# A change to a kernel

A Trainium2 kernel in Tile for eight cores. Each change is traced through the code before it is run; then its result is given, and at the end why.

## The inputs

From the reference program:

~~~python
kernel_name = 'mk_vit_tower_d1_tok_img768_r4_e5d518'
~~~

The reference program's inputs, by name, type and shape, before any split over the cores:

~~~text
x: bfloat16 [16, 2, 128, 128]
L0_tok_proj_w: bfloat16 [192, 512]
L0_tok_proj_b: bfloat16 [192]
L0_tok_pos_emb: bfloat16 [1, 64, 192]
L0_attn_in_proj_w: bfloat16 [768, 192]
L0_attn_conv_w: bfloat16 [384, 1, 4]
L0_attn_conv_b: bfloat16 [384]
L0_attn_x_proj_w: bfloat16 [80, 384]
L0_attn_dt_proj_w: bfloat16 [384, 48]
L0_attn_dt_proj_b: bfloat16 [384]
L0_attn_A_log: bfloat16 [384, 16]
L0_attn_D: bfloat16 [384]
L0_attn_out_proj_w: bfloat16 [192, 384]
L0_attn_alpha: bfloat16 [384]
L0_attn_feature_gating: bfloat16 [384]
L0_ffn_gate_w: bfloat16 [8, 192]
L0_ffn_w1: bfloat16 [8, 512, 192]
L0_ffn_w2: bfloat16 [8, 192, 512]
L0_ffn_w3: bfloat16 [8, 512, 192]
L0_ffn_ws1: bfloat16 [512, 192]
L0_ffn_ws2: bfloat16 [192, 512]
L0_ffn_ws3: bfloat16 [512, 192]
~~~

## The kernel

This version passes the check below.

~~~python
import concourse.bass as bass
import concourse.tile as tile
from concourse import mybir
from concourse.masks import make_identity
BF = mybir.dt.bfloat16
F32 = mybir.dt.float32
U32 = mybir.dt.uint32
ALU = mybir.AluOpType
AF = mybir.ActivationFunctionType
D = 192
I = 384
NS = 16
R = 48
T = 64
TOK = 128
HID = 512
E = 8
EPS = 1e-5
def input_shard_spec():
    return {"x": (("core_a", "core_b", "hbm"), None, None, None)}
def _windows(src2d, rows):
    return [src2d[0:rows, 0:128], src2d[0:rows, 64:192]]
def kernel(tc, ins, outs):
    nc = tc.nc
    x = ins["x"]
    proj_w, proj_b, pos = ins["L0_tok_proj_w"], ins["L0_tok_proj_b"], ins["L0_tok_pos_emb"]
    in_proj_w, conv_w, conv_b = ins["L0_attn_in_proj_w"], ins["L0_attn_conv_w"], ins["L0_attn_conv_b"]
    x_proj_w, dt_proj_w, dt_proj_b = ins["L0_attn_x_proj_w"], ins["L0_attn_dt_proj_w"], ins["L0_attn_dt_proj_b"]
    A_log, Dp, out_proj_w = ins["L0_attn_A_log"], ins["L0_attn_D"], ins["L0_attn_out_proj_w"]
    alpha, fg = ins["L0_attn_alpha"], ins["L0_attn_feature_gating"]
    gate_w = ins["L0_ffn_gate_w"]
    w1, w2, w3 = ins["L0_ffn_w1"], ins["L0_ffn_w2"], ins["L0_ffn_w3"]
    ws1, ws2, ws3 = ins["L0_ffn_ws1"], ins["L0_ffn_ws2"], ins["L0_ffn_ws3"]
    out = outs[0]
    with (
        tc.sbuf_pool(name="const", bufs=1) as cp,
        tc.sbuf_pool(name="work", bufs=1) as wp,
        tc.sbuf_pool(name="rot", bufs=3) as rp,
        tc.psum_pool(name="psA", bufs=3) as pbig,
        tc.psum_pool(name="psB", bufs=2) as pgen,
    ):
        def big(name):
            return pbig.tile([128, 2, 512], F32, name=name, tag="big")
        def gen(name, shape, dt=F32):
            return pgen.tile(shape, dt, name=name, tag="gen")
        xs = wp.tile([64, 8, 8, 16], BF, name="xs")
        nc.sync.dma_start(out=xs[:].rearrange("r p w q -> r (p w q)"), in_=x[:, :, :, :].rearrange("b c h w -> (b c h w)").rearrange("(r f) -> r f", f=1024))
        projT = cp.tile([128, 4, D], BF, name="projT")
        nc.sync.dma_start_transpose(out=projT[:], in_=proj_w[:, :])
        inT = cp.tile([128, 2, 2 * I], BF, name="inT")
        for j, win in enumerate(_windows(in_proj_w, 2 * I)):
            nc.sync.dma_start_transpose(out=inT[:, j:j + 1, :], in_=win)
        posb = cp.tile([65, D], BF, name="posb")
        nc.gpsimd.dma_start(out=posb[0:64, :], in_=pos[0])
        nc.gpsimd.dma_start(out=posb[64:65, :], in_=proj_b[None, :])
        def chan(src, name, extra=None):
            shape = [128, 3] + ([extra] if extra else [])
            t = cp.tile(shape, BF, name=name)
            if extra:
                nc.scalar.dma_start(out=t[:], in_=src.rearrange("(c p) k -> p c k", p=128))
            else:
                nc.gpsimd.dma_start(out=t[:], in_=src.rearrange("(c p) -> p c", p=128))
            return t
        cw_s = chan(conv_w[:, 0, :], "cw_s", 4)
        alog_s = chan(A_log[:, :], "alog_s", NS)
        dtw_s = chan(dt_proj_w[:, :], "dtw_s", R)
        xpn = cp.tile([R, I], BF, name="xpn")
        nc.scalar.dma_start(out=xpn[:], in_=x_proj_w[0:R, :])
        cb_s = chan(conv_b[:], "cb_s")
        dtb_s = chan(dt_proj_b[:], "dtb_s")
        al_s = chan(alpha[:], "al_s")
        d_s = chan(Dp[:], "d_s")
        fg_s = chan(fg[:], "fg_s")
        gw_s = cp.tile([E, D], BF, name="gw_s")
        nc.gpsimd.dma_start(out=gw_s[:], in_=gate_w[:, :])
        xpT = cp.tile([128, 3, R + 2 * NS], BF, name="xpT")
        nc.sync.dma_start_transpose(out=xpT[:], in_=x_proj_w[:, :])
        outT = cp.tile([128, 3, D], BF, name="outT")
        nc.sync.dma_start_transpose(out=outT[:], in_=out_proj_w[:, :])
        def load_pair(a_t, srcs):
            for j in range(2):
                nc.sync.dma_start_transpose(out=a_t[:, j:j + 1, :], in_=srcs[j])
        w1T, w3T, w2T = [], [], []
        sT1 = cp.tile([128, 2, HID], BF, name="sT1")
        load_pair(sT1, _windows(ws1, HID))
        sT3 = cp.tile([128, 2, HID], BF, name="sT3")
        load_pair(sT3, _windows(ws3, HID))
        sT2 = cp.tile([128, 4, D], BF, name="sT2")
        nc.sync.dma_start_transpose(out=sT2[:], in_=ws2[:, :])
        G = 2
        w1f = w1.rearrange("e h d -> (e h) d")
        w3f = w3.rearrange("e h d -> (e h) d")
        w2f = w2.rearrange("e d h -> (e d) h")
        for g in range(E // G):
            t1 = cp.tile([128, 2, G * HID], BF, name=f"t1_{g}")
            t3 = cp.tile([128, 2, G * HID], BF, name=f"t3_{g}")
            t2 = cp.tile([128, 4, G * D], BF, name=f"t2_{g}")
            load_pair(t1, _windows(w1f[g * G * HID:(g + 1) * G * HID], G * HID))
            load_pair(t3, _windows(w3f[g * G * HID:(g + 1) * G * HID], G * HID))
            nc.sync.dma_start_transpose(out=t2[:], in_=w2f[g * G * D:(g + 1) * G * D])
            for i in range(G):
                w1T.append(t1[:, :, i * HID:(i + 1) * HID])
                w3T.append(t3[:, :, i * HID:(i + 1) * HID])
                w2T.append(t2[:, :, i * D:(i + 1) * D])
        w1T.append(sT1[:]); w3T.append(sT3[:]); w2T.append(sT2[:])
        ident = cp.tile([128, 128], BF, name="ident")
        make_identity(nc, ident[:])
        sel = cp.tile([65, 128], BF, name="sel")
        nc.vector.memset(sel[:], 1.0)
        nc.vector.tensor_copy(out=sel[0:64, 0:64], in_=ident[0:64, 0:64])
        nc.vector.tensor_copy(out=sel[0:64, 64:128], in_=ident[0:64, 0:64])
        csel = cp.tile([NS, NS, 128], BF, name="csel")
        nc.vector.tensor_copy(out=csel[:], in_=ident[0:NS, 0:NS].unsqueeze(2).to_broadcast([NS, NS, 128]))
        iota_i = cp.tile([128, E], mybir.dt.int32, name="iota_i")
        nc.gpsimd.iota(iota_i[:], pattern=[[1, E]], base=0, channel_multiplier=0)
        iota_f = cp.tile([128, E], F32, name="iota_f")
        nc.gpsimd.tensor_copy(out=iota_f[:], in_=iota_i[:])
        xpad = [wp.tile([128, 3, 2, T + 3], BF, name="hidpad")]
        hidpad = xpad[0]
        nc.vector.memset(hidpad[:, :, :, 0:3], 0.0)
        dA_t = []
        for i in range(3):
            t = wp.tile([128, 2 * 8, T], F32, name=f"dA{i}")
            nc.gpsimd.memset(t[:, :, 0:1], 0.0)
            dA_t.append(t)
        Aex = cp.tile([128, 3, NS], F32, name="Aex")
        nc.scalar.activation(out=Aex[:], in_=alog_s[:], func=AF.Exp)
        Adiag = cp.tile([128, 3, NS, 128], BF, name="Adiag")
        for c in range(3):
            for n in range(NS):
                eng = nc.vector if c == 0 else nc.gpsimd
                eng.tensor_scalar(out=Adiag[:, c, n, :], in0=ident[:], scalar1=Aex[:, c, n:n + 1], scalar2=None, op0=ALU.mult)
        cw_f = cp.tile([128, 3, 4], F32, name="cw_f")
        nc.vector.tensor_copy(out=cw_f[:], in_=cw_s[:])
        d_f = cp.tile([128, 3], F32, name="d_f")
        nc.vector.tensor_copy(out=d_f[:], in_=d_s[:])
        Cwd = cp.tile([128, 3, 4, 128], BF, name="Cwd")
        Dd = cp.tile([128, 3, 128], BF, name="Dd")
        for c in range(3):
            for k in range(4):
                nc.vector.tensor_scalar(out=Cwd[:, c, k, :], in0=ident[:], scalar1=cw_f[:, c, k:k + 1], scalar2=None, op0=ALU.mult)
            nc.vector.tensor_scalar(out=Dd[:, c, :], in0=ident[:], scalar1=d_f[:, c:c + 1], scalar2=None, op0=ALU.mult)
        mhalf = cp.tile([128, 1], F32, name="mhalf")
        nc.vector.memset(mhalf[:], -0.5)
        xr = wp.tile([64, 8, 8, 16], BF, name="xr")
        nc.vector.tensor_copy(out=xr[:, 0:4].rearrange("r w p q -> r p w q"), in_=xs[:, :, 0:4, :])
        nc.scalar.copy(out=xr[:, 4:8].rearrange("r w p q -> r p w q"), in_=xs[:, :, 4:8, :])
        PTp = gen("PTp", [128, 8, 64], BF)
        for w in range(8):
            nc.tensor.transpose(PTp[:, w, :], xr[:, w].rearrange("r p q -> r (p q)"), ident[0:64, 0:64])
        PT = wp.tile([128, 4, 128], BF, name="PT")
        for j in range(2):
            for h in range(2):
                o = PT[:, 2 * j + h, :].rearrange("f (g w) -> f g w", w=4)
                i_ = PTp[:, j::2, h::2].rearrange("f w g -> f g w")
                if j:
                    nc.scalar.copy(out=o, in_=i_)
                else:
                    nc.vector.tensor_copy(out=o, in_=i_)
        h0p = gen("h0p", [128, D])
        nc.tensor.matmul(h0p[:], lhsT=sel[:], rhs=posb[:], start=True, stop=False)
        for k in range(4):
            nc.tensor.matmul(h0p[:], lhsT=PT[:, k, :], rhs=projT[:, k, :], start=False, stop=(k == 3))
        h0 = wp.tile([128, D], F32, name="h0")
        nc.scalar.copy(out=h0[:], in_=h0p[:])
        def layernorm(src, dst, nm):
            st = wp.tile([128, 6], F32, name="st" + nm)
            nc.vector.bn_stats(out=st[:], in_=src)
            mv = wp.tile([128, 2], F32, name="mv" + nm)
            nc.vector.bn_aggr(out=mv[:], in_=st[:])
            rs = wp.tile([128, 1], F32, name="rs" + nm)
            ve = wp.tile([128, 1], F32, name="ve" + nm)
            nc.vector.tensor_scalar(out=ve[:], in0=mv[:, 1:2], scalar1=EPS, scalar2=None, op0=ALU.add)
            nc.gpsimd.tensor_tensor(out=rs[:], in0=ve[:], in1=mhalf[:], op=ALU.pow)
            nc.vector.tensor_scalar(out=dst, in0=src, scalar1=mv[:, 0:1], scalar2=rs[:], op0=ALU.subtract, op1=ALU.mult)
        def transpose_x(xn, nm):
            p = gen("xTp" + nm, [128, 2, 128], BF)
            nc.tensor.transpose(p[:, 0, :], xn[:, 0:128], ident[:])
            nc.tensor.transpose(p[:, 1, :], xn[:, 64:192], ident[:])
            s = wp.tile([128, 2, 128], BF, name="xT" + nm)
            nc.vector.memset(s[0:64, 1, :], 0.0)
            nc.vector.tensor_copy(out=s[:, 0, :], in_=p[:, 0, :])
            nc.vector.tensor_copy(out=s[64:128, 1, :], in_=p[64:128, 1, :])
            return s
        xn = wp.tile([128, D], BF, name="xn")
        layernorm(h0p[:], xn[:], "1")
        xT = transpose_x(xn, "1")
        hidp = gen("hidp", [128, 3, 128])
        for c in range(3):
            nc.tensor.matmul(hidp[:, c, :], lhsT=inT[:, 0, c * 128:(c + 1) * 128], rhs=xT[:, 0, :], start=True, stop=False)
            nc.tensor.matmul(hidp[:, c, :], lhsT=inT[:, 1, c * 128:(c + 1) * 128], rhs=xT[:, 1, :], start=False, stop=True)
        for c in range(3):
            o = hidpad[:, c, :, 3:3 + T]
            i_ = hidp[:, c, :].rearrange("p (b t) -> p b t", b=2)
            if c == 1:
                nc.vector.tensor_copy(out=o, in_=i_)
            else:
                nc.scalar.copy(out=o, in_=i_)
        convp = gen("convp", [128, 3, 2, T])
        hB = wp.tile([128, 3, 128], BF, name="hB")
        for c in range(3):
            for k in range(4):
                nc.tensor.matmul(convp[:, c, :, :], lhsT=Cwd[:, c, k, :], rhs=hidpad[:, c, :, k:k + T], start=(k == 0), stop=(k == 3))
        for c in range(3):
            nc.scalar.activation(out=hB[:, c, :], in_=convp[:, c].rearrange("p b t -> p (b t)"), func=AF.Silu, bias=cb_s[:, c:c + 1])
        gatep = gen("gatep", [128, 3, 128])
        for c in range(3):
            cc = 3 + c
            nc.tensor.matmul(gatep[:, c, :], lhsT=inT[:, 0, cc * 128:(cc + 1) * 128], rhs=xT[:, 0, :], start=True, stop=False)
            nc.tensor.matmul(gatep[:, c, :], lhsT=inT[:, 1, cc * 128:(cc + 1) * 128], rhs=xT[:, 1, :], start=False, stop=True)
        sg = wp.tile([128, 3, 2, T], BF, name="sg")
        nc.scalar.activation(out=sg[:].rearrange("p c b t -> p c (b t)"), in_=gatep[:], func=AF.Silu)
        nc.gpsimd.tensor_tensor(out=sg[:, :, :, T - 1], in0=sg[:, :, :, T - 1], in1=fg_s[:].unsqueeze(2).to_broadcast([128, 3, 2]), op=ALU.mult)
        dwp = gen("dwp", [R, 3, 128], BF)
        for c in range(3):
            nc.tensor.transpose(dwp[:, c, :], dtw_s[:, c, :], ident[:])
        dwT = cp.tile([R, I], BF, name="dwT")
        nc.scalar.copy(out=dwT[:], in_=dwp[:].rearrange("r c i -> r (c i)"))
        Mdt = cp.tile([128, 3, I], BF, name="Mdt")
        for c in range(3):
            mp = gen("mp", [128, I])
            nc.tensor.matmul(mp[:], lhsT=xpn[:, c * 128:(c + 1) * 128], rhs=dwT[:], start=True, stop=True)
            nc.scalar.copy(out=Mdt[:, c, :], in_=mp[:])
        gwp = gen("gwp", [128, 2, E], BF)
        nc.tensor.transpose(gwp[:, 0, :], gw_s[:, 0:128], ident[0:E, 0:E])
        nc.tensor.transpose(gwp[:, 1, :], gw_s[:, 64:192], ident[0:E, 0:E])
        gwT = cp.tile([128, 2, E], BF, name="gwT")
        nc.scalar.copy(out=gwT[:], in_=gwp[:])
        dtp = gen("dtp", [128, 3, 128])
        for c in range(3):
            for k in range(3):
                nc.tensor.matmul(dtp[:, c, :], lhsT=Mdt[:, k, c * 128:(c + 1) * 128], rhs=hB[:, k, :], start=(k == 0), stop=(k == 2))
        dt = wp.tile([128, 3, 2, T], BF, name="dt")
        for c in range(3):
            nc.scalar.activation(out=dt[:, c].rearrange("p b t -> p (b t)"), in_=dtp[:, c, :], func=AF.Softplus, bias=dtb_s[:, c:c + 1])
        nc.vector.tensor_tensor(out=dt[:, :, :, T - 1], in0=dt[:, :, :, T - 1], in1=al_s[:].unsqueeze(2).to_broadcast([128, 3, 2]), op=ALU.mult)
        u = wp.tile([128, 3, 128], BF, name="u")
        nc.vector.tensor_tensor(out=u[:], in0=dt[:].rearrange("p c b t -> p c (b t)"), in1=hB[:], op=ALU.mult)
        bp = gen("bp", [128, NS])
        for k in range(3):
            nc.tensor.matmul(bp[:], lhsT=hB[:, k, :], rhs=xpT[:, k, R:R + NS], start=(k == 0), stop=(k == 2))
        b_s = wp.tile([128, NS], F32, name="b_s")
        nc.vector.tensor_copy(out=b_s[:], in_=bp[:])
        Bd = wp.tile([128, NS, 128], BF, name="Bd")
        for n in range(NS):
            nc.vector.tensor_scalar(out=Bd[:, n, :], in0=ident[:], scalar1=b_s[:, n:n + 1], scalar2=None, op0=ALU.mult)
        up = gen("up", [128, 3, 128], BF)
        for c in range(3):
            nc.tensor.transpose(up[:, c, :], u[:, c, :], ident[:])
        uT = wp.tile([128, 3, 128], BF, name="uT")
        nc.vector.tensor_copy(out=uT[:], in_=up[:])
        cpp = gen("cpp", [NS, 128])
        for k in range(3):
            nc.tensor.matmul(cpp[:], lhsT=xpT[:, k, R + NS:R + 2 * NS], rhs=hB[:, k, :], start=(k == 0), stop=(k == 2))
        c_s = wp.tile([NS, 128], BF, name="c_s")
        nc.scalar.copy(out=c_s[:], in_=cpp[:])
        Cb = wp.tile([128, NS, 128], BF, name="Cb")
        def emit_C(h):
            t = big("Cp")
            for n in range(8):
                nc.tensor.matmul(t[:, n // 4, (n % 4) * 128:(n % 4 + 1) * 128], lhsT=csel[:, h * 8 + n, :], rhs=c_s[:], start=True, stop=True)
            nc.scalar.copy(out=Cb[:, h * 8:(h + 1) * 8, :].rearrange("p n t -> p (n t)"), in_=t[:].rearrange("p a b -> p (a b)"))
        yB = wp.tile([128, 3, 128], BF, name="yB")
        for c in range(3):
            yp = gen("yp", [128, 128])
            nc.tensor.matmul(yp[:], lhsT=Dd[:, c, :], rhs=hB[:, c, :], start=True, stop=False)
            for h in range(2):
                zt = big("zt")
                for n in range(8):
                    nc.tensor.matmul(zt[:, n // 4, (n % 4) * 128:(n % 4 + 1) * 128], lhsT=Adiag[:, c, h * 8 + n, :],
                                     rhs=dt[:, c].rearrange("p b t -> p (b t)"), start=True, stop=True)
                dA = dA_t[(c * 2 + h) % 3]
                nc.scalar.activation(out=dA[:, :, 1:T], in_=zt[:].rearrange("p a (m t) -> p (a m) t", t=T)[:, :, 1:T], func=AF.Exp, scale=-1.0)
                db = big("db")
                for a in range(2):
                    nc.tensor.matmul(db[:, a, :], lhsT=uT[:, c, :], rhs=Bd[:, h * 8 + a * 4:h * 8 + a * 4 + 4, :].rearrange("p n t -> p (n t)"), start=True, stop=True)
                S = rp.tile([128, 8 * 128], BF, name="S")
                nc.vector.tensor_tensor_scan(out=S[:], data0=dA[:].rearrange("p m t -> p (m t)"), data1=db[:].rearrange("p a b -> p (a b)"),
                                             initial=0.0, op0=ALU.mult, op1=ALU.add)
                if c == 0:
                    emit_C(h)
                pr = rp.tile([128, 8, 128], BF, name="pr")
                eng = nc.gpsimd if (c * 2 + h) in (0, 2) else nc.vector
                eng.tensor_tensor(out=pr[:], in0=S[:].rearrange("p (n t) -> p n t", t=128), in1=Cb[:, h * 8:(h + 1) * 8, :], op=ALU.mult)
                for n in range(8):
                    nc.tensor.matmul(yp[:], lhsT=ident[:], rhs=pr[:, n, :], start=False, stop=(h == 1 and n == 7))
            nc.vector.tensor_tensor(out=yB[:, c, :], in0=yp[:], in1=sg[:, c].rearrange("p b t -> p (b t)"), op=ALU.mult)
        op_ = gen("op_", [128, D])
        for c in range(3):
            nc.tensor.matmul(op_[:], lhsT=yB[:, c, :], rhs=outT[:, c, :], start=(c == 0), stop=(c == 2))
        h2 = wp.tile([128, D], F32, name="h2")
        nc.vector.tensor_tensor(out=h2[:], in0=op_[:], in1=h0[:], op=ALU.add)
        xn2 = wp.tile([128, D], BF, name="xn2")
        layernorm(h2[:], xn2[:], "2")
        x2T = transpose_x(xn2, "2")
        lgp = gen("lgp", [128, E])
        nc.tensor.matmul(lgp[:], lhsT=x2T[:, 0, :], rhs=gwT[:, 0, :], start=True, stop=False)
        nc.tensor.matmul(lgp[:], lhsT=x2T[:, 1, :], rhs=gwT[:, 1, :], start=False, stop=True)
        lg = wp.tile([128, E], F32, name="lg")
        nc.vector.tensor_copy(out=lg[:], in_=lgp[:])
        m8 = wp.tile([128, 8], F32, name="m8")
        nc.vector.max(out=m8[:], in_=lg[:])
        ix = wp.tile([128, 8], U32, name="ix")
        nc.vector.max_index(out=ix[:], in_max=m8[:], in_values=lg[:])
        ixf = wp.tile([128, 2], F32, name="ixf")
        nc.vector.tensor_copy(out=ixf[:], in_=ix[:, 0:2])
        ms = wp.tile([128, 8], F32, name="ms")
        nc.vector.tensor_scalar(out=ms[:], in0=m8[:], scalar1=m8[:, 0:1], scalar2=None, op0=ALU.subtract)
        e8 = wp.tile([128, 8], F32, name="e8")
        zs = wp.tile([128, 1], F32, name="zs")
        nc.scalar.activation(out=e8[:], in_=ms[:], func=AF.Exp, accum_out=zs[:])
        s2 = wp.tile([128, 1], F32, name="s2")
        nc.vector.tensor_tensor(out=s2[:], in0=e8[:, 0:1], in1=e8[:, 1:2], op=ALU.add)
        den = wp.tile([128, 1], F32, name="den")
        nc.vector.scalar_tensor_tensor(out=den[:], in0=zs[:], scalar=1e-20, in1=s2[:], op0=ALU.mult, op1=ALU.add)
        rec = wp.tile([128, 1], F32, name="rec")
        nc.vector.reciprocal(out=rec[:], in_=den[:])
        wt = wp.tile([128, 2], F32, name="wt")
        nc.vector.tensor_scalar(out=wt[:], in0=e8[:, 0:2], scalar1=rec[:], scalar2=None, op0=ALU.mult)
        q0 = wp.tile([128, E], F32, name="q0")
        nc.vector.tensor_scalar(out=q0[:], in0=iota_f[:], scalar1=ixf[:, 0:1], scalar2=wt[:, 0:1], op0=ALU.is_equal, op1=ALU.mult)
        q1 = wp.tile([128, E], F32, name="q1")
        nc.vector.tensor_scalar(out=q1[:], in0=iota_f[:], scalar1=ixf[:, 1:2], scalar2=wt[:, 1:2], op0=ALU.is_equal, op1=ALU.mult)
        cwt = wp.tile([128, E], F32, name="cwt")
        nc.vector.tensor_tensor(out=cwt[:], in0=q0[:], in1=q1[:], op=ALU.add)
        acc = wp.tile([128, D], F32, name="acc")
        mine = wp.tile([128, D], BF, name="mine")
        order = [8] + list(range(8))
        prev = h2
        for oi, e in enumerate(order):
            ab = big("ab")
            for m in range(4):
                ms_ = slice(m * 128, (m + 1) * 128)
                nc.tensor.matmul(ab[:, 0, ms_], lhsT=w1T[e][:, 0, ms_], rhs=x2T[:, 0, :], start=True, stop=False)
                nc.tensor.matmul(ab[:, 0, ms_], lhsT=w1T[e][:, 1, ms_], rhs=x2T[:, 1, :], start=False, stop=True)
            for m in range(4):
                ms_ = slice(m * 128, (m + 1) * 128)
                nc.tensor.matmul(ab[:, 1, ms_], lhsT=w3T[e][:, 0, ms_], rhs=x2T[:, 0, :], start=True, stop=False)
                nc.tensor.matmul(ab[:, 1, ms_], lhsT=w3T[e][:, 1, ms_], rhs=x2T[:, 1, :], start=False, stop=True)
            sl = rp.tile([128, HID], BF, name="sl")
            nc.scalar.activation(out=sl[:], in_=ab[:, 0, :], func=AF.Silu)
            hh = rp.tile([128, HID], BF, name="hh")
            nc.vector.tensor_tensor(out=hh[:], in0=ab[:, 1, :], in1=sl[:], op=ALU.mult)
            yp2 = gen("yp2", [128, D])
            for m in range(4):
                nc.tensor.matmul(yp2[:], lhsT=hh[:, m * 128:(m + 1) * 128], rhs=w2T[e][:, m, :], start=(m == 0), stop=(m == 3))
            dst = mine if oi == 8 else acc
            if e == 8:
                nc.vector.tensor_tensor(out=dst[:], in0=yp2[:], in1=prev[:], op=ALU.add)
            else:
                nc.vector.scalar_tensor_tensor(out=dst[:], in0=yp2[:], scalar=cwt[:, e:e + 1], in1=prev[:], op0=ALU.mult, op1=ALU.add)
            prev = dst
        every = wp.tile([128, 8, D], BF, name="every")
        with tc.collective(replica_groups=[list(range(8))], shared_outs=[every[:]], sems=1) as cc:
            (recv,) = cc.sems
            inc = cc.remote_dma_broadcast_einops(every[:], mine[:], remote_sem=recv, repeat="R p f -> S p R f")
            cc.wait_inc(recv, inc, acquire=[every[:]])
        of = out.rearrange("b n d -> (b n) d").rearrange("(r p) d -> p r d", p=128)
        nc.sync.dma_start(out=of, in_=every[:])
~~~

## The check

Each version is built for the chip and then run in the instruction-level simulator with its race detector on. The run must end, and the outputs must be finite and agree with the reference within bounds. A version can fail by a data race, a semaphore race, a deadlock, NaN or inf, wrong values, a read of memory that it has not written, or a refusal by the build. The simulator fills memory that was never written with NaN and refuses most reads of bytes that still belong to an earlier tile. Tile gives a tile its slot at its first write; tiles of one tag take their slots in the order in which the code first writes them, while other ready work may be reordered; a deadlock over slots is found when the kernel is built.

## Change 1, to the kernel above

~~~diff
--- before.py
+++ after.py
@@ -45,36 +45,38 @@
             return pgen.tile(shape, dt, name=name, tag="gen")
         xs = wp.tile([64, 8, 8, 16], BF, name="xs")
         nc.sync.dma_start(out=xs[:].rearrange("r p w q -> r (p w q)"), in_=x[:, :, :, :].rearrange("b c h w -> (b c h w)").rearrange("(r f) -> r f", f=1024))
+        alog_s = cp.tile([128, 3, NS], BF, name="alog_s")
+        nc.scalar.dma_start(out=alog_s[:], in_=A_log.rearrange("(c p) k -> p c k", p=128))
+        cw_s = cp.tile([128, 3, 4], BF, name="cw_s")
+        nc.scalar.dma_start(out=cw_s[:], in_=conv_w[:, 0, :].rearrange("(c p) k -> p c k", p=128))
+        nc.scalar.preload_act_table_set("natural_log_exp_and_others")
+        ident = cp.tile([128, 128], BF, name="ident")
+        make_identity(nc, ident[:])
+        posb = cp.tile([65, D], BF, name="posb")
+        nc.gpsimd.dma_start(out=posb[0:64, :], in_=pos[0])
+        nc.gpsimd.dma_start(out=posb[64:65, :], in_=proj_b[None, :])
         projT = cp.tile([128, 4, D], BF, name="projT")
         nc.sync.dma_start_transpose(out=projT[:], in_=proj_w[:, :])
         inT = cp.tile([128, 2, 2 * I], BF, name="inT")
         for j, win in enumerate(_windows(in_proj_w, 2 * I)):
             nc.sync.dma_start_transpose(out=inT[:, j:j + 1, :], in_=win)
-        posb = cp.tile([65, D], BF, name="posb")
-        nc.gpsimd.dma_start(out=posb[0:64, :], in_=pos[0])
-        nc.gpsimd.dma_start(out=posb[64:65, :], in_=proj_b[None, :])
-        def chan(src, name, extra=None):
-            shape = [128, 3] + ([extra] if extra else [])
-            t = cp.tile(shape, BF, name=name)
-            if extra:
-                nc.scalar.dma_start(out=t[:], in_=src.rearrange("(c p) k -> p c k", p=128))
-            else:
-                nc.gpsimd.dma_start(out=t[:], in_=src.rearrange("(c p) -> p c", p=128))
+        def chan(eng, src, name):
+            t = cp.tile([128, 3], BF, name=name)
+            eng.dma_start(out=t[:], in_=src.rearrange("(c p) -> p c", p=128))
             return t
-        cw_s = chan(conv_w[:, 0, :], "cw_s", 4)
-        alog_s = chan(A_log[:, :], "alog_s", NS)
-        dtw_s = chan(dt_proj_w[:, :], "dtw_s", R)
+        cb_s = chan(nc.gpsimd, conv_b[:], "cb_s")
+        dtb_s = chan(nc.gpsimd, dt_proj_b[:], "dtb_s")
+        dtw_s = cp.tile([128, 3, R], BF, name="dtw_s")
+        nc.sync.dma_start(out=dtw_s[:], in_=dt_proj_w.rearrange("(c p) k -> p c k", p=128))
         xpn = cp.tile([R, I], BF, name="xpn")
-        nc.scalar.dma_start(out=xpn[:], in_=x_proj_w[0:R, :])
-        cb_s = chan(conv_b[:], "cb_s")
-        dtb_s = chan(dt_proj_b[:], "dtb_s")
-        al_s = chan(alpha[:], "al_s")
-        d_s = chan(Dp[:], "d_s")
-        fg_s = chan(fg[:], "fg_s")
-        gw_s = cp.tile([E, D], BF, name="gw_s")
-        nc.gpsimd.dma_start(out=gw_s[:], in_=gate_w[:, :])
+        nc.sync.dma_start(out=xpn[:], in_=x_proj_w[0:R, :])
         xpT = cp.tile([128, 3, R + 2 * NS], BF, name="xpT")
         nc.sync.dma_start_transpose(out=xpT[:], in_=x_proj_w[:, :])
+        al_s = chan(nc.sync, alpha[:], "al_s")
+        d_s = chan(nc.sync, Dp[:], "d_s")
+        fg_s = chan(nc.sync, fg[:], "fg_s")
+        gw_s = cp.tile([E, D], BF, name="gw_s")
+        nc.sync.dma_start(out=gw_s[:], in_=gate_w[:, :])
         outT = cp.tile([128, 3, D], BF, name="outT")
         nc.sync.dma_start_transpose(out=outT[:], in_=out_proj_w[:, :])
         def load_pair(a_t, srcs):
@@ -87,10 +89,10 @@
         load_pair(sT3, _windows(ws3, HID))
         sT2 = cp.tile([128, 4, D], BF, name="sT2")
         nc.sync.dma_start_transpose(out=sT2[:], in_=ws2[:, :])
-        G = 2
         w1f = w1.rearrange("e h d -> (e h) d")
         w3f = w3.rearrange("e h d -> (e h) d")
         w2f = w2.rearrange("e d h -> (e d) h")
+        G = 4
         for g in range(E // G):
             t1 = cp.tile([128, 2, G * HID], BF, name=f"t1_{g}")
             t3 = cp.tile([128, 2, G * HID], BF, name=f"t3_{g}")
@@ -103,199 +105,241 @@
                 w3T.append(t3[:, :, i * HID:(i + 1) * HID])
                 w2T.append(t2[:, :, i * D:(i + 1) * D])
         w1T.append(sT1[:]); w3T.append(sT3[:]); w2T.append(sT2[:])
-        ident = cp.tile([128, 128], BF, name="ident")
-        make_identity(nc, ident[:])
+        def diag(out, vals, m):
+            nc.gpsimd.affine_select(out=out, in_=vals.unsqueeze(2).to_broadcast([128, m, 128]), compare_op=ALU.is_equal, fill=0.0, base=0,
+                                    pattern=[[0, m], [-1, 128]], channel_multiplier=1)
+        eps_t = cp.tile([128, 1], F32, name="eps_t")
+        nc.vector.memset(eps_t[:], EPS)
+        one_t = cp.tile([128, 1], F32, name="one_t")
+        nc.vector.memset(one_t[:], 1.0)
         sel = cp.tile([65, 128], BF, name="sel")
         nc.vector.memset(sel[:], 1.0)
-        nc.vector.tensor_copy(out=sel[0:64, 0:64], in_=ident[0:64, 0:64])
-        nc.vector.tensor_copy(out=sel[0:64, 64:128], in_=ident[0:64, 0:64])
-        csel = cp.tile([NS, NS, 128], BF, name="csel")
-        nc.vector.tensor_copy(out=csel[:], in_=ident[0:NS, 0:NS].unsqueeze(2).to_broadcast([NS, NS, 128]))
-        iota_i = cp.tile([128, E], mybir.dt.int32, name="iota_i")
-        nc.gpsimd.iota(iota_i[:], pattern=[[1, E]], base=0, channel_multiplier=0)
-        iota_f = cp.tile([128, E], F32, name="iota_f")
-        nc.gpsimd.tensor_copy(out=iota_f[:], in_=iota_i[:])
-        xpad = [wp.tile([128, 3, 2, T + 3], BF, name="hidpad")]
-        hidpad = xpad[0]
+        hidpad = wp.tile([128, 3, 2, T + 3], BF, name="hidpad")
         nc.vector.memset(hidpad[:, :, :, 0:3], 0.0)
+        c_s = wp.tile([128, 128], BF, name="c_s")
+        nc.vector.memset(c_s[:], 0.0)
+        xTs = []
+        for nm in "12":
+            t = wp.tile([128, 2, 128], BF, name="xT" + nm)
+            nc.vector.memset(t[0:64, 1, :], 0.0)
+            xTs.append(t)
         dA_t = []
         for i in range(3):
             t = wp.tile([128, 2 * 8, T], F32, name=f"dA{i}")
-            nc.gpsimd.memset(t[:, :, 0:1], 0.0)
+            nc.vector.memset(t[:, :, 0:1], 0.0)
             dA_t.append(t)
-        Aex = cp.tile([128, 3, NS], F32, name="Aex")
-        nc.scalar.activation(out=Aex[:], in_=alog_s[:], func=AF.Exp)
-        Adiag = cp.tile([128, 3, NS, 128], BF, name="Adiag")
-        for c in range(3):
-            for n in range(NS):
-                eng = nc.vector if c == 0 else nc.gpsimd
-                eng.tensor_scalar(out=Adiag[:, c, n, :], in0=ident[:], scalar1=Aex[:, c, n:n + 1], scalar2=None, op0=ALU.mult)
-        cw_f = cp.tile([128, 3, 4], F32, name="cw_f")
-        nc.vector.tensor_copy(out=cw_f[:], in_=cw_s[:])
-        d_f = cp.tile([128, 3], F32, name="d_f")
-        nc.vector.tensor_copy(out=d_f[:], in_=d_s[:])
-        Cwd = cp.tile([128, 3, 4, 128], BF, name="Cwd")
-        Dd = cp.tile([128, 3, 128], BF, name="Dd")
-        for c in range(3):
-            for k in range(4):
-                nc.vector.tensor_scalar(out=Cwd[:, c, k, :], in0=ident[:], scalar1=cw_f[:, c, k:k + 1], scalar2=None, op0=ALU.mult)
-            nc.vector.tensor_scalar(out=Dd[:, c, :], in0=ident[:], scalar1=d_f[:, c:c + 1], scalar2=None, op0=ALU.mult)
-        mhalf = cp.tile([128, 1], F32, name="mhalf")
-        nc.vector.memset(mhalf[:], -0.5)
+        nc.vector.tensor_copy(out=sel[0:64, :].rearrange("p (a t) -> p a t", a=2), in_=ident[0:64, 0:64].unsqueeze(1).to_broadcast([64, 2, 64]))
         xr = wp.tile([64, 8, 8, 16], BF, name="xr")
         nc.vector.tensor_copy(out=xr[:, 0:4].rearrange("r w p q -> r p w q"), in_=xs[:, :, 0:4, :])
         nc.scalar.copy(out=xr[:, 4:8].rearrange("r w p q -> r p w q"), in_=xs[:, :, 4:8, :])
+        Aex = cp.tile([128, 3, NS], BF, name="Aex")
+        nc.scalar.activation(out=Aex[:], in_=alog_s[:], func=AF.Exp)
+        Cwd = cp.tile([128, 12, 128], BF, name="Cwd")
+        diag(Cwd[:], cw_s[:].rearrange("p c k -> p (c k)"), 12)
+        Adiag = cp.tile([128, 3, NS, 128], BF, name="Adiag")
+        for c in range(3):
+            diag(Adiag[:, c], Aex[:, c, :], NS)
         PTp = gen("PTp", [128, 8, 64], BF)
         for w in range(8):
             nc.tensor.transpose(PTp[:, w, :], xr[:, w].rearrange("r p q -> r (p q)"), ident[0:64, 0:64])
         PT = wp.tile([128, 4, 128], BF, name="PT")
         for j in range(2):
-            for h in range(2):
-                o = PT[:, 2 * j + h, :].rearrange("f (g w) -> f g w", w=4)
-                i_ = PTp[:, j::2, h::2].rearrange("f w g -> f g w")
-                if j:
-                    nc.scalar.copy(out=o, in_=i_)
-                else:
-                    nc.vector.tensor_copy(out=o, in_=i_)
+            o = PT[:, 2 * j:2 * j + 2, :].rearrange("f h (g w) -> f h g w", w=4)
+            i_ = PTp[:, j::2, :].rearrange("f w (g h) -> f h g w", h=2)
+            if j:
+                nc.scalar.copy(out=o, in_=i_)
+            else:
+                nc.vector.tensor_copy(out=o, in_=i_)
+        def embed(p, stop):
+            nc.tensor.matmul(p[:], lhsT=sel[:], rhs=posb[:], start=True, stop=False)
+            for k in range(4):
+                nc.tensor.matmul(p[:], lhsT=PT[:, k, :], rhs=projT[:, k, :], start=False, stop=(stop and k == 3))
         h0p = gen("h0p", [128, D])
-        nc.tensor.matmul(h0p[:], lhsT=sel[:], rhs=posb[:], start=True, stop=False)
-        for k in range(4):
-            nc.tensor.matmul(h0p[:], lhsT=PT[:, k, :], rhs=projT[:, k, :], start=False, stop=(k == 3))
-        h0 = wp.tile([128, D], F32, name="h0")
-        nc.scalar.copy(out=h0[:], in_=h0p[:])
+        embed(h0p, True)
         def layernorm(src, dst, nm):
             st = wp.tile([128, 6], F32, name="st" + nm)
             nc.vector.bn_stats(out=st[:], in_=src)
             mv = wp.tile([128, 2], F32, name="mv" + nm)
             nc.vector.bn_aggr(out=mv[:], in_=st[:])
+            lv = wp.tile([128, 1], F32, name="lv" + nm)
+            nc.scalar.activation(out=lv[:], in_=mv[:, 1:2], func=AF.Ln, bias=eps_t[:])
             rs = wp.tile([128, 1], F32, name="rs" + nm)
-            ve = wp.tile([128, 1], F32, name="ve" + nm)
-            nc.vector.tensor_scalar(out=ve[:], in0=mv[:, 1:2], scalar1=EPS, scalar2=None, op0=ALU.add)
-            nc.gpsimd.tensor_tensor(out=rs[:], in0=ve[:], in1=mhalf[:], op=ALU.pow)
+            nc.scalar.activation(out=rs[:], in_=lv[:], func=AF.Exp, scale=-0.5)
             nc.vector.tensor_scalar(out=dst, in0=src, scalar1=mv[:, 0:1], scalar2=rs[:], op0=ALU.subtract, op1=ALU.mult)
-        def transpose_x(xn, nm):
-            p = gen("xTp" + nm, [128, 2, 128], BF)
+        def transpose_x(xn, i):
+            p = gen(f"xTp{i}", [128, 2, 128], BF)
             nc.tensor.transpose(p[:, 0, :], xn[:, 0:128], ident[:])
             nc.tensor.transpose(p[:, 1, :], xn[:, 64:192], ident[:])
-            s = wp.tile([128, 2, 128], BF, name="xT" + nm)
-            nc.vector.memset(s[0:64, 1, :], 0.0)
+            s = xTs[i]
             nc.vector.tensor_copy(out=s[:, 0, :], in_=p[:, 0, :])
-            nc.vector.tensor_copy(out=s[64:128, 1, :], in_=p[64:128, 1, :])
+            nc.scalar.copy(out=s[64:128, 1, :], in_=p[64:128, 1, :])
             return s
         xn = wp.tile([128, D], BF, name="xn")
         layernorm(h0p[:], xn[:], "1")
-        xT = transpose_x(xn, "1")
+        nc.scalar.preload_act_table_set("silu_and_others")
+        xT = transpose_x(xn, 0)
         hidp = gen("hidp", [128, 3, 128])
         for c in range(3):
-            nc.tensor.matmul(hidp[:, c, :], lhsT=inT[:, 0, c * 128:(c + 1) * 128], rhs=xT[:, 0, :], start=True, stop=False)
-            nc.tensor.matmul(hidp[:, c, :], lhsT=inT[:, 1, c * 128:(c + 1) * 128], rhs=xT[:, 1, :], start=False, stop=True)
+            for j in range(2):
+                nc.tensor.matmul(hidp[:, c, :], lhsT=inT[:, j, c * 128:(c + 1) * 128], rhs=xT[:, j, :], start=(j == 0), stop=(j == 1))
         for c in range(3):
             o = hidpad[:, c, :, 3:3 + T]
             i_ = hidp[:, c, :].rearrange("p (b t) -> p b t", b=2)
             if c == 1:
+                nc.scalar.copy(out=o, in_=i_)
+            else:
                 nc.vector.tensor_copy(out=o, in_=i_)
-            else:
-                nc.scalar.copy(out=o, in_=i_)
-        convp = gen("convp", [128, 3, 2, T])
-        hB = wp.tile([128, 3, 128], BF, name="hB")
-        for c in range(3):
-            for k in range(4):
-                nc.tensor.matmul(convp[:, c, :, :], lhsT=Cwd[:, c, k, :], rhs=hidpad[:, c, :, k:k + T], start=(k == 0), stop=(k == 3))
-        for c in range(3):
-            nc.scalar.activation(out=hB[:, c, :], in_=convp[:, c].rearrange("p b t -> p (b t)"), func=AF.Silu, bias=cb_s[:, c:c + 1])
         gatep = gen("gatep", [128, 3, 128])
         for c in range(3):
             cc = 3 + c
-            nc.tensor.matmul(gatep[:, c, :], lhsT=inT[:, 0, cc * 128:(cc + 1) * 128], rhs=xT[:, 0, :], start=True, stop=False)
-            nc.tensor.matmul(gatep[:, c, :], lhsT=inT[:, 1, cc * 128:(cc + 1) * 128], rhs=xT[:, 1, :], start=False, stop=True)
+            for j in range(2):
+                nc.tensor.matmul(gatep[:, c, :], lhsT=inT[:, j, cc * 128:(cc + 1) * 128], rhs=xT[:, j, :], start=(j == 0), stop=(j == 1))
         sg = wp.tile([128, 3, 2, T], BF, name="sg")
         nc.scalar.activation(out=sg[:].rearrange("p c b t -> p c (b t)"), in_=gatep[:], func=AF.Silu)
-        nc.gpsimd.tensor_tensor(out=sg[:, :, :, T - 1], in0=sg[:, :, :, T - 1], in1=fg_s[:].unsqueeze(2).to_broadcast([128, 3, 2]), op=ALU.mult)
+        convp = big("convp")[:, 0, 0:384].rearrange("p (c b t) -> p c b t", c=3, b=2)
+        hB = wp.tile([128, 3, 128], BF, name="hB")
+        for c in range(3):
+            for k in range(4):
+                nc.tensor.matmul(convp[:, c, :, :], lhsT=Cwd[:, c * 4 + k, :], rhs=hidpad[:, c, :, k:k + T], start=(k == 0), stop=(k == 3))
+        for c in range(3):
+            nc.scalar.activation(out=hB[:, c, :], in_=convp[:, c].rearrange("p b t -> p (b t)"), func=AF.Silu, bias=cb_s[:, c:c + 1])
+        nc.scalar.preload_act_table_set("natural_log_exp_and_others")
+        dtb_f = cp.tile([128, 3], F32, name="dtb_f")
+        nc.vector.tensor_copy(out=dtb_f[:], in_=dtb_s[:])
         dwp = gen("dwp", [R, 3, 128], BF)
         for c in range(3):
             nc.tensor.transpose(dwp[:, c, :], dtw_s[:, c, :], ident[:])
         dwT = cp.tile([R, I], BF, name="dwT")
-        nc.scalar.copy(out=dwT[:], in_=dwp[:].rearrange("r c i -> r (c i)"))
+        nc.vector.tensor_copy(out=dwT[:], in_=dwp[:].rearrange("r c i -> r (c i)"))
         Mdt = cp.tile([128, 3, I], BF, name="Mdt")
         for c in range(3):
             mp = gen("mp", [128, I])
             nc.tensor.matmul(mp[:], lhsT=xpn[:, c * 128:(c + 1) * 128], rhs=dwT[:], start=True, stop=True)
-            nc.scalar.copy(out=Mdt[:, c, :], in_=mp[:])
+            if c == 1:
+                nc.scalar.copy(out=Mdt[:, c, :], in_=mp[:])
+            else:
+                nc.vector.tensor_copy(out=Mdt[:, c, :], in_=mp[:])
+        dtp = big("dtp")[:, 0, 0:384].rearrange("p (c t) -> p c t", c=3)
+        for c in range(3):
+            for k in range(3):
+                nc.tensor.matmul(dtp[:, c, :], lhsT=Mdt[:, k, c * 128:(c + 1) * 128], rhs=hB[:, k, :], start=(k == 0), stop=(k == 2))
+        bp = gen("bp", [128, NS])
+        for k in range(3):
+            nc.tensor.matmul(bp[:], lhsT=hB[:, k, :], rhs=xpT[:, k, R:R + NS], start=(k == 0), stop=(k == 2))
+        cpp = gen("cpp", [R + 2 * NS, 128])
+        for k in range(3):
+            nc.tensor.matmul(cpp[:], lhsT=xpT[:, k, :], rhs=hB[:, k, :], start=(k == 0), stop=(k == 2))
+        dt = wp.tile([128, 3, 2, T], BF, name="dt")
+        u = wp.tile([128, 3, 128], BF, name="u")
+        vm = wp.tile([128, 3, 128], F32, name="vm")
+        ev = wp.tile([128, 3, 128], F32, name="ev")
+        b_s = wp.tile([128, NS], F32, name="b_s")
+        for c in range(3):
+            nc.vector.tensor_scalar(out=vm[:, c, :], in0=dtp[:, c, :], scalar1=dtb_f[:, c:c + 1], scalar2=20.0, op0=ALU.add, op1=ALU.min)
+        nc.vector.tensor_copy(out=b_s[:], in_=bp[:])
+        for c in range(3):
+            nc.scalar.activation(out=ev[:, c, :], in_=vm[:, c, :], func=AF.Exp)
+            nc.scalar.activation(out=ev[:, c, :], in_=ev[:, c, :], func=AF.Ln, bias=one_t[:])
+            nc.vector.scalar_tensor_tensor(out=dt[:, c].rearrange("p b t -> p (b t)"), in0=dtp[:, c, :], scalar=dtb_f[:, c:c + 1], in1=ev[:, c, :], op0=ALU.add, op1=ALU.max)
+            nc.vector.tensor_tensor(out=dt[:, c, :, T - 1], in0=dt[:, c, :, T - 1], in1=al_s[:, c:c + 1].to_broadcast([128, 2]), op=ALU.mult)
+            nc.vector.tensor_tensor(out=u[:, c, :], in0=dt[:, c].rearrange("p b t -> p (b t)"), in1=hB[:, c, :], op=ALU.mult)
+        nc.scalar.copy(out=c_s[64:80, :], in_=cpp[64:80, :])
+        Bd = wp.tile([128, NS, 128], BF, name="Bd")
+        diag(Bd[:, 0:8], b_s[:, 0:8], 8)
+        diag(Bd[:, 8:16], b_s[:, 8:16], 8)
+        Dd = cp.tile([128, 3, 128], BF, name="Dd")
+        diag(Dd[:], d_s[:], 3)
+        csel = cp.tile([128, NS, 128], BF, name="csel")
+        nc.vector.tensor_copy(out=csel[:], in_=ident[:, 64:64 + NS].unsqueeze(2).to_broadcast([128, NS, 128]))
+        nc.gpsimd.tensor_tensor(out=sg[:, :, :, T - 1], in0=sg[:, :, :, T - 1], in1=fg_s[:].unsqueeze(2).to_broadcast([128, 3, 2]), op=ALU.mult)
+        up = gen("up", [128, 3, 128], BF)
+        uT = wp.tile([128, 3, 128], BF, name="uT")
+        for c in range(3):
+            nc.tensor.transpose(up[:, c, :], u[:, c, :], ident[:])
+            nc.vector.tensor_copy(out=uT[:, c, :], in_=up[:, c, :])
+        iota_i = cp.tile([128, E], mybir.dt.int32, name="iota_i")
+        nc.gpsimd.iota(iota_i[:], pattern=[[1, E]], base=0, channel_multiplier=0)
+        iota_f = cp.tile([128, E], F32, name="iota_f")
+        nc.gpsimd.tensor_copy(out=iota_f[:], in_=iota_i[:])
+        Cb = wp.tile([128, NS, 128], BF, name="Cb")
+        def emit_C(q):
+            t = gen("Cp", [128, 4, 128])
+            for n in range(4):
+                nc.tensor.matmul(t[:, n, :], lhsT=csel[:, q * 4 + n, :], rhs=c_s[:], start=True, stop=True)
+            nc.scalar.copy(out=Cb[:, q * 4:(q + 1) * 4, :], in_=t[:])
+        yB = wp.tile([128, 3, 128], BF, name="yB")
+        units = [(c, h) for c in range(3) for h in range(2)]
+        dbs, Ss, prs, yps = {}, {}, {}, {}
+        def prep(i):
+            c, h = units[i]
+            zt = big("zt")
+            for n in range(8):
+                nc.tensor.matmul(zt[:, n // 4, (n % 4) * 128:(n % 4 + 1) * 128], lhsT=Adiag[:, c, h * 8 + n, :],
+                                 rhs=dt[:, c].rearrange("p b t -> p (b t)"), start=True, stop=True)
+            dA = dA_t[i % 3]
+            z4 = zt[:].rearrange("p a (m t) -> p (a m) t", t=T)
+            for a in range(2 if i == 0 else 1):
+                m = slice(a * 8, a * 8 + 8) if i == 0 else slice(0, 16)
+                nc.scalar.activation(out=dA[:, m, 1:T], in_=z4[:, m, 1:T], func=AF.Exp, scale=-1.0)
+            db = big("db")
+            for a in range(2):
+                nc.tensor.matmul(db[:, a, :], lhsT=uT[:, c, :], rhs=Bd[:, h * 8 + a * 4:h * 8 + a * 4 + 4, :].rearrange("p n t -> p (n t)"), start=True, stop=True)
+            dbs[i] = (dA, db)
+        def scan(i):
+            dA, db = dbs[i]
+            S = rp.tile([128, 8, 128], BF, name="S")
+            pr = rp.tile([128, 8, 128], BF, name="pr")
+            c, h = units[i]
+            parts = 2 if i in (0, 5) else 1
+            w = 16 // parts
+            for a in range(parts):
+                nc.vector.tensor_tensor_scan(out=S[:].rearrange("p n (b t) -> p (n b t)", b=2)[:, a * w * T:(a + 1) * w * T], data0=dA[:, a * w:(a + 1) * w, :].rearrange("p m t -> p (m t)"),
+                                             data1=db[:].rearrange("p a b -> p (a b)")[:, a * w * T:(a + 1) * w * T],
+                                             initial=0.0, op0=ALU.mult, op1=ALU.add)
+                if i == 5:
+                    nc.vector.tensor_tensor(out=pr[:, a * 4:a * 4 + 4, :], in0=S[:, a * 4:a * 4 + 4, :], in1=Cb[:, h * 8 + a * 4:h * 8 + a * 4 + 4, :], op=ALU.mult)
+            if i != 5:
+                nc.gpsimd.tensor_tensor(out=pr[:], in0=S[:], in1=Cb[:, h * 8:(h + 1) * 8, :], op=ALU.mult)
+            prs[i] = pr
+        def ysum(i):
+            c, h = units[i]
+            if h == 0:
+                yps[c] = gen("yp", [128, 128])
+                nc.tensor.matmul(yps[c][:], lhsT=Dd[:, c, :], rhs=hB[:, c, :], start=True, stop=False)
+            for n in range(8):
+                nc.tensor.matmul(yps[c][:], lhsT=ident[:], rhs=prs[i][:, n, :], start=False, stop=(h == 1 and n == 7))
+            if h == 1:
+                nc.vector.tensor_tensor(out=yB[:, c, :], in0=yps[c][:], in1=sg[:, c].rearrange("p b t -> p (b t)"), op=ALU.mult)
+        prep(0)
+        scan(0)
+        emit_C(0); emit_C(1)
+        prep(1)
+        scan(1)
+        emit_C(2); emit_C(3)
         gwp = gen("gwp", [128, 2, E], BF)
         nc.tensor.transpose(gwp[:, 0, :], gw_s[:, 0:128], ident[0:E, 0:E])
         nc.tensor.transpose(gwp[:, 1, :], gw_s[:, 64:192], ident[0:E, 0:E])
         gwT = cp.tile([128, 2, E], BF, name="gwT")
         nc.scalar.copy(out=gwT[:], in_=gwp[:])
-        dtp = gen("dtp", [128, 3, 128])
-        for c in range(3):
-            for k in range(3):
-                nc.tensor.matmul(dtp[:, c, :], lhsT=Mdt[:, k, c * 128:(c + 1) * 128], rhs=hB[:, k, :], start=(k == 0), stop=(k == 2))
-        dt = wp.tile([128, 3, 2, T], BF, name="dt")
-        for c in range(3):
-            nc.scalar.activation(out=dt[:, c].rearrange("p b t -> p (b t)"), in_=dtp[:, c, :], func=AF.Softplus, bias=dtb_s[:, c:c + 1])
-        nc.vector.tensor_tensor(out=dt[:, :, :, T - 1], in0=dt[:, :, :, T - 1], in1=al_s[:].unsqueeze(2).to_broadcast([128, 3, 2]), op=ALU.mult)
-        u = wp.tile([128, 3, 128], BF, name="u")
-        nc.vector.tensor_tensor(out=u[:], in0=dt[:].rearrange("p c b t -> p c (b t)"), in1=hB[:], op=ALU.mult)
-        bp = gen("bp", [128, NS])
-        for k in range(3):
-            nc.tensor.matmul(bp[:], lhsT=hB[:, k, :], rhs=xpT[:, k, R:R + NS], start=(k == 0), stop=(k == 2))
-        b_s = wp.tile([128, NS], F32, name="b_s")
-        nc.vector.tensor_copy(out=b_s[:], in_=bp[:])
-        Bd = wp.tile([128, NS, 128], BF, name="Bd")
-        for n in range(NS):
-            nc.vector.tensor_scalar(out=Bd[:, n, :], in0=ident[:], scalar1=b_s[:, n:n + 1], scalar2=None, op0=ALU.mult)
-        up = gen("up", [128, 3, 128], BF)
-        for c in range(3):
-            nc.tensor.transpose(up[:, c, :], u[:, c, :], ident[:])
-        uT = wp.tile([128, 3, 128], BF, name="uT")
-        nc.vector.tensor_copy(out=uT[:], in_=up[:])
-        cpp = gen("cpp", [NS, 128])
-        for k in range(3):
-            nc.tensor.matmul(cpp[:], lhsT=xpT[:, k, R + NS:R + 2 * NS], rhs=hB[:, k, :], start=(k == 0), stop=(k == 2))
-        c_s = wp.tile([NS, 128], BF, name="c_s")
-        nc.scalar.copy(out=c_s[:], in_=cpp[:])
-        Cb = wp.tile([128, NS, 128], BF, name="Cb")
-        def emit_C(h):
-            t = big("Cp")
-            for n in range(8):
-                nc.tensor.matmul(t[:, n // 4, (n % 4) * 128:(n % 4 + 1) * 128], lhsT=csel[:, h * 8 + n, :], rhs=c_s[:], start=True, stop=True)
-            nc.scalar.copy(out=Cb[:, h * 8:(h + 1) * 8, :].rearrange("p n t -> p (n t)"), in_=t[:].rearrange("p a b -> p (a b)"))
-        yB = wp.tile([128, 3, 128], BF, name="yB")
-        for c in range(3):
-            yp = gen("yp", [128, 128])
-            nc.tensor.matmul(yp[:], lhsT=Dd[:, c, :], rhs=hB[:, c, :], start=True, stop=False)
-            for h in range(2):
-                zt = big("zt")
-                for n in range(8):
-                    nc.tensor.matmul(zt[:, n // 4, (n % 4) * 128:(n % 4 + 1) * 128], lhsT=Adiag[:, c, h * 8 + n, :],
-                                     rhs=dt[:, c].rearrange("p b t -> p (b t)"), start=True, stop=True)
-                dA = dA_t[(c * 2 + h) % 3]
-                nc.scalar.activation(out=dA[:, :, 1:T], in_=zt[:].rearrange("p a (m t) -> p (a m) t", t=T)[:, :, 1:T], func=AF.Exp, scale=-1.0)
-                db = big("db")
-                for a in range(2):
-                    nc.tensor.matmul(db[:, a, :], lhsT=uT[:, c, :], rhs=Bd[:, h * 8 + a * 4:h * 8 + a * 4 + 4, :].rearrange("p n t -> p (n t)"), start=True, stop=True)
-                S = rp.tile([128, 8 * 128], BF, name="S")
-                nc.vector.tensor_tensor_scan(out=S[:], data0=dA[:].rearrange("p m t -> p (m t)"), data1=db[:].rearrange("p a b -> p (a b)"),
-                                             initial=0.0, op0=ALU.mult, op1=ALU.add)
-                if c == 0:
-                    emit_C(h)
-                pr = rp.tile([128, 8, 128], BF, name="pr")
-                eng = nc.gpsimd if (c * 2 + h) in (0, 2) else nc.vector
-                eng.tensor_tensor(out=pr[:], in0=S[:].rearrange("p (n t) -> p n t", t=128), in1=Cb[:, h * 8:(h + 1) * 8, :], op=ALU.mult)
-                for n in range(8):
-                    nc.tensor.matmul(yp[:], lhsT=ident[:], rhs=pr[:, n, :], start=False, stop=(h == 1 and n == 7))
-            nc.vector.tensor_tensor(out=yB[:, c, :], in0=yp[:], in1=sg[:, c].rearrange("p b t -> p (b t)"), op=ALU.mult)
+        for i in range(2, 6):
+            prep(i)
+            ysum(i - 2)
+            scan(i)
+        ysum(4)
         op_ = gen("op_", [128, D])
-        for c in range(3):
-            nc.tensor.matmul(op_[:], lhsT=yB[:, c, :], rhs=outT[:, c, :], start=(c == 0), stop=(c == 2))
+        embed(op_, False)
+        for c in range(2):
+            nc.tensor.matmul(op_[:], lhsT=yB[:, c, :], rhs=outT[:, c, :], start=False, stop=False)
+        ysum(5)
+        nc.tensor.matmul(op_[:], lhsT=yB[:, 2, :], rhs=outT[:, 2, :], start=False, stop=True)
+        xn2 = wp.tile([128, D], BF, name="xn2")
+        layernorm(op_[:], xn2[:], "2")
         h2 = wp.tile([128, D], F32, name="h2")
-        nc.vector.tensor_tensor(out=h2[:], in0=op_[:], in1=h0[:], op=ALU.add)
-        xn2 = wp.tile([128, D], BF, name="xn2")
-        layernorm(h2[:], xn2[:], "2")
-        x2T = transpose_x(xn2, "2")
+        nc.scalar.copy(out=h2[:], in_=op_[:])
+        x2T = transpose_x(xn2, 1)
         lgp = gen("lgp", [128, E])
-        nc.tensor.matmul(lgp[:], lhsT=x2T[:, 0, :], rhs=gwT[:, 0, :], start=True, stop=False)
-        nc.tensor.matmul(lgp[:], lhsT=x2T[:, 1, :], rhs=gwT[:, 1, :], start=False, stop=True)
+        for j in range(2):
+            nc.tensor.matmul(lgp[:], lhsT=x2T[:, j, :], rhs=gwT[:, j, :], start=(j == 0), stop=(j == 1))
         lg = wp.tile([128, E], F32, name="lg")
         nc.vector.tensor_copy(out=lg[:], in_=lgp[:])
         m8 = wp.tile([128, 8], F32, name="m8")
@@ -323,33 +367,44 @@
         nc.vector.tensor_scalar(out=q1[:], in0=iota_f[:], scalar1=ixf[:, 1:2], scalar2=wt[:, 1:2], op0=ALU.is_equal, op1=ALU.mult)
         cwt = wp.tile([128, E], F32, name="cwt")
         nc.vector.tensor_tensor(out=cwt[:], in0=q0[:], in1=q1[:], op=ALU.add)
+        nc.scalar.preload_act_table_set("silu_and_others")
         acc = wp.tile([128, D], F32, name="acc")
         mine = wp.tile([128, D], BF, name="mine")
         order = [8] + list(range(8))
-        prev = h2
-        for oi, e in enumerate(order):
+        abs_ = {}
+        def up_proj(e):
             ab = big("ab")
-            for m in range(4):
-                ms_ = slice(m * 128, (m + 1) * 128)
-                nc.tensor.matmul(ab[:, 0, ms_], lhsT=w1T[e][:, 0, ms_], rhs=x2T[:, 0, :], start=True, stop=False)
-                nc.tensor.matmul(ab[:, 0, ms_], lhsT=w1T[e][:, 1, ms_], rhs=x2T[:, 1, :], start=False, stop=True)
-            for m in range(4):
-                ms_ = slice(m * 128, (m + 1) * 128)
-                nc.tensor.matmul(ab[:, 1, ms_], lhsT=w3T[e][:, 0, ms_], rhs=x2T[:, 0, :], start=True, stop=False)
-                nc.tensor.matmul(ab[:, 1, ms_], lhsT=w3T[e][:, 1, ms_], rhs=x2T[:, 1, :], start=False, stop=True)
+            for a, wT in ((0, w1T[e]), (1, w3T[e])):
+                for m in range(4):
+                    ms_ = slice(m * 128, (m + 1) * 128)
+                    for j in range(2):
+                        nc.tensor.matmul(ab[:, a, ms_], lhsT=wT[:, j, ms_], rhs=x2T[:, j, :], start=(j == 0), stop=(j == 1))
             sl = rp.tile([128, HID], BF, name="sl")
-            nc.scalar.activation(out=sl[:], in_=ab[:, 0, :], func=AF.Silu)
             hh = rp.tile([128, HID], BF, name="hh")
-            nc.vector.tensor_tensor(out=hh[:], in0=ab[:, 1, :], in1=sl[:], op=ALU.mult)
+            parts = 2 if e == 7 else 1
+            w = HID // parts
+            for q in range(parts):
+                qs = slice(q * w, (q + 1) * w)
+                nc.scalar.activation(out=sl[:, qs], in_=ab[:, 0, qs], func=AF.Silu)
+                nc.vector.tensor_tensor(out=hh[:, qs], in0=ab[:, 1, qs], in1=sl[:, qs], op=ALU.mult)
+            abs_[e] = hh
+        def down_proj(e, prev):
+            hh = abs_[e]
             yp2 = gen("yp2", [128, D])
             for m in range(4):
                 nc.tensor.matmul(yp2[:], lhsT=hh[:, m * 128:(m + 1) * 128], rhs=w2T[e][:, m, :], start=(m == 0), stop=(m == 3))
-            dst = mine if oi == 8 else acc
+            dst = mine if e == 7 else acc
             if e == 8:
                 nc.vector.tensor_tensor(out=dst[:], in0=yp2[:], in1=prev[:], op=ALU.add)
             else:
                 nc.vector.scalar_tensor_tensor(out=dst[:], in0=yp2[:], scalar=cwt[:, e:e + 1], in1=prev[:], op0=ALU.mult, op1=ALU.add)
-            prev = dst
+            return dst
+        prev = h2
+        up_proj(order[0])
+        for oi in range(9):
+            if oi + 1 < 9:
+                up_proj(order[oi + 1])
+            prev = down_proj(order[oi], prev)
         every = wp.tile([128, 8, D], BF, name="every")
         with tc.collective(replica_groups=[list(range(8))], shared_outs=[every[:]], sems=1) as cc:
             (recv,) = cc.sems
~~~

### Trace

1. The hunks, in order.
 - Loads: `alog_s`, `cw_s` on the scalar queue; `posb`, `cb_s`, `dtb_s` on gpsimd; `dtw_s`, `xpn`, `al_s`, `d_s`, `fg_s`, `gw_s` on sync. `ident` is made earlier. Activation-set preloads are added.
 - Expert weights: `G = 4`, so two groups in place of four.
 - Constants: `diag` by `affine_select`; `eps_t`, `one_t`, `c_s` [128,128], `xTs`; memsets move to vector.
 - Embedding: `PT` copies merged; `embed` used twice, the second time into `op_`.
 - Layernorm: Ln and Exp replace the pow.
 - SSM front: `convp` and `dtp` move to tag "big"; softplus is built from Exp and Ln; `cpp` becomes [80,128]; `csel` becomes [128,16,128].
 - SSM loop: `emit_C(q)` fills a quarter of `Cb` from a "gen" tile; `prep`, `scan`, `ysum` are issued as a pipeline.
 - Experts: `up_proj` runs one expert ahead of `down_proj`.

2. Does `G = 4` change space or indices? With G=2 there are four groups of 4096+4096+3072 bytes per partition, 45056 in all. With G=4 there are two groups of 8192+8192+6144, again 45056. `i * HID` runs over 0, 512, 1024, 1536 inside 2048 columns, and eight entries are appended before the shared expert. This closes.

3. Is `diag` the same matrix? The predicate is `p - j == 0`, from `channel_multiplier=1` and `[-1, 128]`, with 0 over m. The diagonal keeps `vals`, and the rest is 0.0. `Cwd[:, c * 4 + k, :]` matches the merge `p (c k)` of 12. `Aex` is now BF, but `Adiag` was rounded to BF already. All operands are in SBUF, so the PSUM ban on GpSimd is not met. Closed.

4. Does the merged `PT` copy keep the permutation? The old read took `h::2` of the 64 columns, index 2g+h. The new one splits `(g h)` with h=2, also 2g+h, and writes `PT[:, 2j+h]` at (g w). It has three free dimensions of 2, 32 and 4. Same values.

5. Is the second `embed` sound? It opens `op_` with `start=True`, adds four products with no stop, then adds `yB` 0 and 1. `ysum(5)` then writes `yps[2]`, and `yB` 2 closes the group. The Trainium skill (PSUM) states that a first matmul clears bits over its own 2 KiB bank. `yps[2]` and `op_` are two "gen" tiles in two banks, so neither clears the other. `h2` then equals the old sum of `op_` and `h0`.

6. Layernorm: `rs = exp(-0.5 * ln(var + EPS))` equals the old power. `eps_t` is filled by a memset before use. Softplus: `ev = ln(exp(min(x,20)) + 1)` and `dt = max(x, ev)`. Below 20 softplus exceeds x; above, x is taken. No overflow occurs. `al_s` multiplies column T-1 before `u` is formed, as before.

7. Does `c_s` with the new `csel` select the right rows? `xpT[:, k, :]` has 80 columns, so `cpp` rows 64 to 79 hold C (R+NS=64). They land in `c_s[64:80, :]`, and the remaining rows are zero by memset. `csel[p, n, :]` is one where p = 64+n. The product is C row n on all partitions, with zeros times zeros elsewhere. Closed by `ident[:, 64:64 + NS]`.

8. "gen" has two slots; first writes run PTp, h0p, xTp0, hidp, gatep, dwp, three mp, bp, cpp, up, four Cp, gwp, yp 0, yp 1, yp 2, op_, xTp1, lgp. At most two are needed at once: bp with cpp, then yp 2 with op_. `up` waits for bp, freed by the `b_s` copy. xTp1 waits for yp 2, freed by `yB[:, 2]`. lgp waits for op_ or xTp1, both read by then. No cycle over these slots appears.

9. "big" has three slots of two banks, so 6 banks plus 2 for "gen" makes 8. First writes run convp, dtp, zt0, db0 (convp's slot after `hB`), zt1 (dtp's, after `dt`), db1 (zt0's, after dA). For i=2, zt2 takes db0's slot, freed by the scan of 0. The last, db5, follows the same pattern. Closed.

10. The scan halves: for i=0 `parts = 2`, `w = 8`, and the slices are columns 0 to 511 and 512 to 1023. `dA[:, a*8, 0]` is 0.0 by memset, so restarting with `initial=0.0` loses nothing. The third dA tile rotates by `i % 3`; dA of i=3 is rewritten after the scan of 0. Values are unchanged.

11. Who writes `Cb` before it is read? The tile is declared by `Cb = wp.tile([128, NS, 128], BF, name="Cb")`, with no memset. The only writer is inside `emit_C`: `nc.scalar.copy(out=Cb[:, q * 4:(q + 1) * 4, :], in_=t[:])`. The readers are inside `scan`. For i different from 5: `nc.gpsimd.tensor_tensor(out=pr[:], in0=S[:], in1=Cb[:, h * 8:(h + 1) * 8, :], op=ALU.mult)`. This multiply is part of `scan`, not of `ysum`.

12. The calls by hand: `prep(0)`; `scan(0)`; `emit_C(0); emit_C(1)`; `prep(1)`; `scan(1)`; `emit_C(2); emit_C(3)`. With i=0, (c, h) = (0, 0), so `scan(0)` traces a read of `Cb[:, 0:8, :]`. At that point no `emit_C` has been called and no byte of `Cb` is written. With i=1, h=1, and `scan(1)` reads `Cb[:, 8:16, :]`, while quarters 2 and 3 come one line later. From i=2 on, all four quarters exist.

13. Could scheduling repair this? Dependencies follow the traced order, so the later copy into `Cb[:, 0:4]` is a write after that read and must wait for it. Reordering of ready work therefore cannot put the copy first. In the earlier kernel `if c == 0: emit_C(h)` stood between the scan and the multiply; that position is lost here, since the multiply moved into `scan` and `emit_C` is called after it.

14. What the read meets: a tile takes its slot at its first write, and here its first accessor is a read. Either the tile has no written bytes, or they are NaN fill; `pr` of units 0 and 1 would carry that into `yps[0]`, `yB` and everything after. Either way the primary fault is a read with no earlier writer.

15. Remaining places. `up_proj(order[oi + 1])` ahead of `down_proj` keeps two `ab` and two `hh` alive; "big" and `rp` have three. `mine` is written only for e=7, the last of `order`. The final collective is untouched. The set name "silu_and_others" and long DMA transposes of 2048 rows are points where the Trainium skill does not say; nothing printed refuses them.

16. Weighing: the arithmetic, slots and banks close. The one fault is certain on every schedule: `scan(0)` reads `Cb` before its first write, and `scan(1)` does the same for the other half. The forecast is a failure as a read of never-written memory. A NaN downstream would only be its consequence, and a refusal by the build is the less likely way for the same fault to show.

Verdict before the run: it reads memory that it has not written, or goes out of bounds (chance of passing: 3 in 100).

### Result

The version read memory that it had not written, or went out of bounds.

~~~text
concourse.bass_interp.WorkerFailure: Worker process crashed during simulation: 1 (exit code 1), 2 (exit code 1), 3 (exit code 1), 4 (exit code 1), 5 (exit code 1), 6 (exit code 1), 7 (exit code 1), 8 (exit code 1)
Worker 1 raised RuntimeError: Attempt to read data for sbuf tensor Cb_357 (id: 68) accessed memory that's uninitialized
(The other workers' errors are in this exception's `raised`, and on stderr.)
~~~

## Trying a fix

Step 12 already found it: the uninitialized read of `Cb_357` is the one traced by `scan(0)`, with `scan(1)` repeating the slip on the other half. Each pair of `emit_C` calls must precede its `scan`; moving the calls keeps the multiply inside `scan` and the pipeline intact.

~~~diff
--- before.py
+++ after.py
@@ -312,9 +312,9 @@
                 nc.vector.tensor_tensor(out=yB[:, c, :], in0=yps[c][:], in1=sg[:, c].rearrange("p b t -> p (b t)"), op=ALU.mult)
         prep(0)
+        emit_C(0); emit_C(1)
         scan(0)
-        emit_C(0); emit_C(1)
         prep(1)
+        emit_C(2); emit_C(3)
         scan(1)
-        emit_C(2); emit_C(3)
         gwp = gen("gwp", [128, 2, E], BF)
         nc.tensor.transpose(gwp[:, 0, :], gw_s[:, 0:128], ident[0:E, 0:E])
~~~

Quarters 0 and 1 are written before unit 0 reads `Cb[:, 0:8, :]`, quarters 2 and 3 before unit 1 reads the rest. `scan` writes no PSUM tile, so the order of first writes under "gen" and "big" is unchanged and no new slot cycle arises. The run stopped early, so later code is untested: the rounding of the new softplus and layernorm could still change an expert choice. That risk appears small. Chance of passing: 88 in 100.

The patched version passed the check.

The run confirms the repair and brings no second fault; the patched version was not run on a chip. It cures the fault: both halves of `Cb` are written before they are read. "Each pair of `emit_C` calls must precede its `scan`" is too strong: only the multiply needs them, and it could instead follow `emit_C` outside `scan`. Nothing is given up in each engine's traced order, since `emit_C` uses TensorE and ScalarE, `scan` VectorE and GpSimd.

## Why change 1 failed

Dependencies follow the order in which the code writes the accesses: a copy written after the read is a write after it and cannot be moved ahead. In the original kernel `if c == 0: emit_C(h)` stood between the scan and the multiply and protected the read.

A chip would be harmed too: the code orders each product before the copies that fill its half of `Cb`, so both take whatever SBUF held, and `yps[0]` sums them (not run).

The trace in hindsight. Step 12 decided it, by laying the `scan` calls beside the `emit_C` calls; step 13 showed that reordering cannot help.

Step 7 is false in "zeros times zeros elsewhere": in rows 64 to 79 the fifteen unselected rows are zero times the C values; only rows outside that range are zero on both sides. The selected row is still right.

Step 8's list stops at `lgp` and step 9 calls `db5` the last: both leave out the experts' tiles, nine `yp2` in "gen" and nine `ab` in "big".

Step 14's open choice is settled: the message says uninitialized, at simulation. Step 15 is false in "two `ab`": when `up_proj` returns, the last reads of its `ab` are already traced and `down_proj` reads only `hh`, so only `hh` is carried from one call to the next; the slots suffice all the same. The patched version keeps the set name "silu_and_others" and the 2048-row transposes left open in step 15; the check accepts them, which says nothing about a chip.

To carry over. When a read of a tile is moved into a helper, or the calls of helpers are reordered, list the call order and check, for every trip of that helper, that the part of each tile it reads is written by code that is traced before that read, in an earlier call or earlier in the same one.
